# A change to a kernel

A Trainium2 kernel in Tile. Each change is traced through the code before it is run; then its result is given, and at the end why.

## The kernel

This version passes the check below. Parts that the changes do not touch are left out, as marked.

~~~python
import math
from contextlib import ExitStack
import concourse.bass as bass
import concourse.tile as tile
from concourse import mybir
from concourse.bass import ds, ts
# ... lines 7 to 17 stand in the diff
DI, NH, DH, DST, DCONV = 3072, 48, 64, 128, 4
NC = DI // P
TB = 512
# ... lines 21 to 27 stand in the diff
EPS = 1e-5
ZERO_POINT = 128.0
@with_exitstack
# ... lines 31 to 350 stand in the diff
    w = ctx.enter_context(tc.tile_pool(name="xa_w", bufs=1))
    NTT = T // P
    wq = w.tile([P, 2, DIM], F32)
    nc.sync.dma_start(out=wq, in_=a["wq"].rearrange("(c p) n -> p c n", p=P))
    wkv = w.tile([P, 2 * DIM], F32)
    nc.sync.dma_start(out=wkv, in_=a["wkv"])
    pos = w.tile([P, NTT, 2], F32)
    nc.sync.dma_start(out=pos, in_=a["pos"].rearrange("(t p) d -> p t d", p=P))
    ctxT = w.tile([P, T], F32)
    for i in range(4):
        nc.scalar.dma_start(out=ctxT[:, ts(i, T // 4)], in_=a["ctxT"][:, ts(i, T // 4)])
    wo = w.tile([P, 2, DIM], F32)
    nc.sync.dma_start(out=wo, in_=a["wo"].rearrange("(c p) n -> p c n", p=P))
    bo = w.tile([P, DIM], F32)
    nc.sync.dma_start(out=bo, in_=a["bo"].to_broadcast([P, DIM]))
    blk16 = w.tile([P, 16], F32)
    nc.gpsimd.memset(blk16, 1.0)
    nc.gpsimd.affine_select(
        out=blk16, in_=blk16, compare_op=ALU.is_ge, fill=0.0, base=0,
        pattern=[[-HD, 16]], channel_multiplier=1,
    )
    nc.gpsimd.affine_select(
        out=blk16, in_=blk16, compare_op=ALU.is_ge, fill=0.0, base=HD - 1,
        pattern=[[HD, 16]], channel_multiplier=-1,
    )
    blk = w.tile([P, 4], F32)
    nc.vector.tensor_reduce(blk, blk16.rearrange("p (r j) -> p j r", j=4), AX.X, ALU.add)
    FREQ = (1.0, 10000.0 ** -0.5)
    ang = w.tile([P, 2, NTT, 2, 2], F32)
    for f in range(2):
        nc.vector.tensor_scalar(ang[:, 0, :, :, f], pos, FREQ[f], None, ALU.mult)
    ang_s = ang[:, 0].rearrange("p t a f -> p (t a f)")
    ang_c = ang[:, 1].rearrange("p t a f -> p (t a f)")
    nc.vector.tensor_scalar(ang_c, ang_s, math.pi / 2, None, ALU.add)
    turns = w.tile([P, 2 * NTT * 4], F32)
    ang_f = ang.rearrange("p s t a f -> p (s t a f)")
    MAGIC = 1.5 * 2.0**23
    HI = 6.28125
    LO = 2.0 * math.pi - HI
    nc.vector.tensor_scalar(turns, ang_f, 1.0 / (2.0 * math.pi), MAGIC, ALU.mult, ALU.add)
    nc.vector.tensor_scalar(turns, turns, MAGIC, None, ALU.subtract)
    nc.vector.scalar_tensor_tensor(ang_f, turns, -HI, ang_f, ALU.mult, ALU.add)
    nc.vector.scalar_tensor_tensor(ang_f, turns, -LO, ang_f, ALU.mult, ALU.add)
    PI_IN = 3.1415925
    nc.vector.tensor_scalar(ang_f, ang_f, PI_IN, -PI_IN, ALU.min, ALU.max)
    cos8 = w.tile([P, NTT * 4, 2], F32)
    sin8 = w.tile([P, NTT * 4, 2], F32)
    for i in range(2):
        nc.scalar.activation(cos8[:, :, i], ang_c, AF.Sin)
    nc.scalar.activation(sin8[:, :, 0], ang_s, AF.Sin, scale=-1.0)
    nc.scalar.activation(sin8[:, :, 1], ang_s, AF.Sin)
    vblk = []
    for i in range(2):
        vt = w.tile([P, 2, XH // 2, 2 * (HD + 1)], F32, tag=f"vblk{i}", name=f"vblk{i}")
        nc.gpsimd.memset(vt, 0.0)
        nc.gpsimd.memset(vt[0:64, :, :, HD : HD + 1], 1.0)
        nc.gpsimd.memset(vt[64:128, :, :, 2 * HD + 1 :], 1.0)
        vblk.append(vt)
    x2p = ctx.enter_context(tc.tile_pool(name="x2", bufs=NB))
    x2 = []
    with ExitStack() as st:
        kp = st.enter_context(tc.tile_pool(name="xa_k", bufs=2))
        p_l = st.enter_context(tc.tile_pool(name="p_l", bufs=2, space=PSUM))
        p_e = st.enter_context(tc.tile_pool(name="p_e", bufs=2, space=PSUM))
        p_m = st.enter_context(tc.tile_pool(name="p_m", bufs=2, space=PSUM))
        def m_tile(shape, name):
            return p_m.tile(shape, F32, tag="m", name=name)
        def stage_qkv(t):
            x = xres[t // NT][:, t % NT, :]
            tp = m_tile([P, 2, P], "x_tp")
            for c in range(2):
                nc.tensor.transpose(tp[:, c, :], x[:, ts(c, P)], ident)
            xT = kp.tile([P, 2, P], F32, tag="xT", name="xT")
            nc.scalar.copy(xT, tp)
            qk = m_tile([P, 2 * XH, HD], "qk")
            qk_f = qk.rearrange("p h d -> p (h d)")
            for c in range(2):
                nc.tensor.matmul(
                    out=qk_f[:, 0:DIM], lhsT=xT[:, c, :], rhs=wq[:, c, :],
                    start=c == 0, stop=c == 1,
                )
            nc.tensor.matmul(
                out=qk_f[:, DIM:], lhsT=ctxT[:, ts(t, P)], rhs=wkv[:, 0:DIM],
                start=True, stop=True,
            )
            cs = cos8.rearrange("p (t j) u -> p t (j u)", j=4)[:, t, None, :]
# ... lines 437 to 439 left out
            nc.vector.tensor_tensor(rot, qk, cs.to_broadcast([P, 2 * XH, HD]), ALU.mult)
            qk_p = qk.rearrange("p h (j u) -> p h j u", u=2)
            sw_p = swp.rearrange("p h (j u) -> p h j u", u=2)
            for i in range(2):
                nc.vector.tensor_tensor(
                    sw_p[:, :, :, i], qk_p[:, :, :, 1 - i],
                    sn[:, :, :, i].to_broadcast([P, 2 * XH, 4]), ALU.mult,
                )
            nc.gpsimd.tensor_tensor(rot, rot, swp, ALU.add)
            vp = m_tile([P, 2, XH // 2, HD], "vp")
            wv = wkv[:, DIM:].rearrange("p (u r d) -> p r u d", r=2, d=HD)
            for r in range(2):
                for b in range(2):
                    nc.tensor.matmul(
                        out=vp[r * S : (r + 1) * S, b],
                        lhsT=ctxT[:, ds(t * P + b * S, S)], rhs=wv[:, r],
# ... lines 456 to 458 left out
            for r in range(2):
                rows = slice(r * S, (r + 1) * S)
                nc.scalar.copy(vb[rows, :, :, ds(r * (HD + 1), HD)], vp[rows])
            tp = m_tile([P, 4, P], "qk_tp")
            rot_f = rot.rearrange("p h d -> p (h d)")
            for c in range(4):
                nc.tensor.transpose(tp[:, c, :], rot_f[:, ts(c, P)], ident)
            qT = kp.tile([P, 2, P], F32, tag="qT", name="qT")
            nc.scalar.copy(qT, tp[:, 0:2, :])
            kb = kp.tile([P, 4, 4, S], F32, tag="kb", name="kb")
            nc.vector.tensor_tensor(
                kb,
                tp[:, 2:4, :].rearrange("p g (b k) -> p (g b) k", k=S)[:, :, None, :]
                .to_broadcast([P, 4, 4, S]),
                blk[:, None, :, None].to_broadcast([P, 4, 4, S]),
                ALU.mult,
            )
            return qT, kb, vb
        def stage_soft(qT, kb):
            halves = []
            for hf in range(2):
                lg = p_l.tile([P, 2, 2, 4 * S], F32, tag="lg", name="lg")
                for g in range(2):
                    for b in range(2):
                        for rr in range(2):
                            r = 2 * hf + rr
                            rows = slice(32 * r, 32 * r + 32)
                            nc.tensor.matmul(
                                out=lg[b * S : (b + 1) * S, rr, g, :],
                                lhsT=qT[rows, g, ts(b, S)],
                                rhs=kb[rows, 2 * g + b].rearrange("p j k -> p (j k)"),
                                start=True, stop=True,
                            )
                lg_v = lg.rearrange("p r g (j k) -> p (r g j) k", k=S)
                mx = kp.tile([P, 16], F32, tag="mx", name="mx")
                nc.vector.tensor_reduce(mx, lg_v, AX.X, ALU.max)
                e = kp.tile([P, 16, S], F32, tag="e", name="e")
                nc.vector.tensor_tensor(
                    e, lg_v, mx[:, :, None].to_broadcast([P, 16, S]), ALU.subtract
                )
                nc.scalar.activation(e, e, AF.Exp, scale=float(HD) ** -0.5)
                halves.append(e)
            return halves
        def stage_av(t, halves, vb, r4):
            eT = kp.tile([P, 16, P], F32, tag="eT", name="eT")
            for hf in range(2):
                for q in range(2):
                    tp = p_e.tile([P, 4, P], F32, tag="e", name="e_tp")
                    for i in range(4):
                        nc.tensor.transpose(
                            tp[:, i, :],
                            halves[hf][:, ds(2 * (4 * q + i), 2), :].rearrange("p h k -> p (h k)"),
                            ident,
                        )
                    nc.scalar.copy(eT[:, ds(8 * hf + 4 * q, 4), :], tp)
            av = m_tile([P, XH, HD + 1], "av")
            av_u = av.rearrange("p (u r) d -> p u (r d)", r=2)
            for r in range(4):
                for g in range(2):
                    for j2 in range(2):
                        u = 8 * g + 2 * r + j2
                        for b in range(2):
                            nc.tensor.matmul(
                                out=av_u[b * S : (b + 1) * S, u, :],
                                lhsT=eT[:, 4 * r + 2 * g + j2, ts(b, S)],
# ... lines 524 to 526 left out
            nc.vector.reciprocal(rc, av[:, :, HD])
            at = kp.tile([P, XH, HD], F32, tag="at", name="at")
            nc.vector.tensor_tensor(
                at, av[:, :, 0:HD], rc[:, :, None].to_broadcast([P, XH, HD]), ALU.mult
            )
            at_f = at.rearrange("p h d -> p (h d)")
            tp = m_tile([P, 2, P], "at_tp")
            for c in range(2):
                nc.tensor.transpose(tp[:, c, :], at_f[:, ts(c, P)], ident)
            atT = kp.tile([P, 2, P], F32, tag="atT", name="atT")
            nc.scalar.copy(atT, tp)
            xb = kp.tile([P, DIM], F32, tag="xb", name="xb")
            nc.gpsimd.tensor_tensor(xb, xres[t // NT][:, t % NT, :], bo, ALU.add)
            ps = m_tile([P, DIM], "wo_ps")
            for c in range(2):
                nc.tensor.matmul(
                    out=ps, lhsT=atT[:, c, :], rhs=wo[:, c, :], start=c == 0, stop=c == 1
                )
            nc.vector.tensor_tensor(r4[:, t % NT, :], ps, xb, ALU.add)
        nxt = stage_qkv(0)
        for t in range(NTT):
            qT, kb, vb = nxt
            halves = stage_soft(qT, kb)
            if t + 1 < NTT:
                nxt = stage_qkv(t + 1)
            if t % NT == 0:
                r4 = kp.tile([P, NT, DIM], F32, tag="r4", name="r4")
            stage_av(t, halves, vb, r4)
            if t % NT == NT - 1:
                x2t = x2p.tile([P, NT, DIM], F32, tag="x2", name="x2t")
                layernorm(kp, r4, x2t)
                x2.append(x2t)
    fw = ctx.enter_context(tc.tile_pool(name="ff_w", bufs=1))
    f1 = ctx.enter_context(tc.tile_pool(name="ff_1", bufs=1))
    fk = ctx.enter_context(tc.tile_pool(name="ff_k", bufs=2))
    p_g = ctx.enter_context(tc.tile_pool(name="p_g", bufs=4, space=PSUM))
    p_t = ctx.enter_context(tc.tile_pool(name="p_t", bufs=2, space=PSUM))
    p_d = ctx.enter_context(tc.tile_pool(name="p_d", bufs=2, space=PSUM))
    def dequantize(wt, qt, sc, n):
        nc.vector.tensor_scalar(wt, qt, -ZERO_POINT, None, ALU.add)
        nc.vector.tensor_tensor(wt, wt, sc[:, None, :].to_broadcast([wt.shape[0], n, sc.shape[-1]]), ALU.mult)
    w_gu = []
    for name in ("gate", "up"):
# ... lines 570 to 572 left out
        nc.sync.dma_start(out=sc, in_=a[f"s_{name}"].to_broadcast([P, HID]))
        wt = fw.tile([P, 2, HID], F32, tag=f"w_{name}", name=f"w_{name}")
        dequantize(wt, qt, sc, 2)
        w_gu.append(wt)
    NF1 = HID // P
    REST = HID - NF1 * P
    qt = f1.tile([P, NF, DIM], I32, tag="q_down", name="q_down")
# ... lines 580 to 582 left out
    nc.sync.dma_start(out=qt[0:REST, NF1, :], in_=a["w_down"][NF1 * P :])
    sc = f1.tile([P, DIM], F32, tag="s_down", name="s_down")
    nc.sync.dma_start(out=sc, in_=a["s_down"].to_broadcast([P, DIM]))
    wd = fw.tile([P, NF, DIM], F32, tag="w_down", name="w_down")
    dequantize(wd[:, 0:NF1, :], qt[:, 0:NF1, :], sc, NF1)
    dequantize(wd[0:REST, NF1:, :], qt[0:REST, NF1:, :], sc[0:REST], 1)
    out_v = out.rearrange("(n t p) d -> n p t d", t=NT, p=P)
    def ff_up(s):
        xT = fk.tile([P, 2, TB], F32, tag="xT", name="xT")
        for c in range(2):
            tp = p_t.tile([P, NT, P], F32, tag="t", name="x_tp")
            for t in range(NT):
                nc.tensor.transpose(tp[:, t, :], x2[s][:, t, ts(c, P)], ident)
            nc.scalar.copy(xT[:, c, :], tp.rearrange("p t d -> p (t d)"))
        hT = fk.tile([P, NF, TB], F32, tag="hT", name="hT")
        for f in range(NF):
            n = P if f < NF1 else REST
            gu = []
            for wt in w_gu:
                ps = p_g.tile([P, TB], F32, tag="g", name="gu_ps")
                for c in range(2):
                    nc.tensor.matmul(
                        out=ps[0:n], lhsT=wt[:, c, ds(f * P, n)], rhs=xT[:, c, :],
                        start=c == 0, stop=c == 1,
                    )
                gu.append(ps)
            sg = fk.tile([P, TB], F32, tag="sg", name="sg")
            nc.scalar.activation(sg[0:n], gu[0][0:n], AF.Silu)
            nc.vector.tensor_tensor(hT[0:n, f, :], sg[0:n], gu[1][0:n], ALU.mult)
        return hT
    def ff_down(s, hT):
        r = fk.tile([P, NT, DIM], F32, tag="r", name="r")
        for t in range(NT):
            ps = p_d.tile([P, DIM], F32, tag="d", name="d_ps")
            for f in range(NF):
                n = P if f < NF1 else REST
                nc.tensor.matmul(
                    out=ps, lhsT=hT[0:n, f, ts(t, P)], rhs=wd[0:n, f, :],
                    start=f == 0, stop=f == NF - 1,
                )
            nc.vector.tensor_tensor(r[:, t, :], ps, x2[s][:, t, :], ALU.add)
        o = fk.tile([P, NT, DIM], F32, tag="o", name="o")
        layernorm(fk, r, o)
        nc.sync.dma_start(out=out_v[s], in_=o)
    hT = ff_up(0)
    for s in range(NB):
        cur = hT
        if s + 1 < NB:
            hT = ff_up(s + 1)
        ff_down(s, cur)
def kernel(**inputs):
    import numpy as _np
    import concourse.bacc as _bacc
    from concourse.bass_utils import run_bass_kernel_spmd as _run
    i = {k: _np.asarray(v) for k, v in inputs.items()}
    def at(name):
# ... lines 639 to 659 stand in the diff
        "bo": i["L0_xattn_bout"].reshape(1, DIM),
        "w_gate": i["L0_ffn_wq_gate"].T,
        "s_gate": i["L0_ffn_s_gate"].reshape(1, HID),
        "w_up": i["L0_ffn_wq_up"].T,
        "s_up": i["L0_ffn_s_up"].reshape(1, HID),
        "w_down": i["L0_ffn_wq_down"].T,
        "s_down": i["L0_ffn_s_down"].reshape(1, DIM),
    }
    nc = _bacc.Bacc("TRN2", target_bir_lowering=False, num_devices=1)
    arrays, args = {}, {}
    for name, v in laid.items():
        v = _np.ascontiguousarray(v)
        arrays[f"in_{name}"] = v
        args[name] = nc.dram_tensor(
            f"in_{name}", v.shape, mybir.dt.from_np(v.dtype), kind="ExternalInput"
        ).ap()
    o = nc.dram_tensor("out_x", (T, DIM), F32, kind="ExternalOutput").ap()
    with tile.TileContext(nc) as tc:
        decoder_kernel(tc, args, o)
    r = _run(nc, [arrays], core_ids=[0])
    return r.results[0]["out_x"].reshape(B, S, DIM)
~~~

## The check

Each version is built for the chip and then run in the instruction-level simulator with its race detector on. The run must end, and the outputs must be finite and agree with the reference within bounds. A version can fail by a data race, a semaphore race, a deadlock, NaN or inf, wrong values, a read of memory that it has not written, or a refusal by the build. The simulator fills memory that was never written with NaN and refuses most reads of bytes that still belong to an earlier tile. Tile gives a tile its slot at its first write; tiles of one tag take their slots in the order in which the code first writes them, while other ready work may be reordered; a deadlock over slots is found when the kernel is built.

## Change 1, to the kernel above

~~~diff
--- before.py
+++ after.py
@@ -7,11 +7,13 @@
 from concourse.masks import make_identity
 from concourse._compat import with_exitstack
 F32 = mybir.dt.float32
+FR = mybir.dt.float32r
 I32 = mybir.dt.int32
 AF = mybir.ActivationFunctionType
 ALU = mybir.AluOpType
 AX = mybir.AxisListType
 PSUM = bass.MemoryType.PSUM
+DRAM = bass.MemoryType.DRAM
 P = 128
 B, S, DIM = 64, 64, 256
 T = B * S
@@ -21,7 +23,6 @@
 NB = T // TB
 NT = TB // P
 NSQ = TB // S
-GRP = 3
 XH, HD = 32, 8
 HID = 704
 NF = 6
@@ -31,320 +32,479 @@
 def decoder_kernel(ctx: ExitStack, tc: tile.TileContext, a: dict, out: bass.AP):
     nc = tc.nc
     const = ctx.enter_context(tc.tile_pool(name="const", bufs=1))
+    dram = ctx.enter_context(tc.tile_pool(name="x1_dram", bufs=1, space=DRAM))
     ident = const.tile([P, P], F32)
     make_identity(nc, ident)
     eps = const.tile([P, 1], F32)
     nc.gpsimd.memset(eps, EPS)
     ones = const.tile([P, 1], F32)
     nc.gpsimd.memset(ones, 1.0)
-    cum_m = const.tile([P, P], F32)
-    nc.gpsimd.memset(cum_m, 1.0)
-    nc.gpsimd.affine_select(
-        out=cum_m, in_=cum_m, compare_op=ALU.is_ge, fill=0.0, base=0,
-        pattern=[[1, P]], channel_multiplier=-1,
-    )
-    nc.gpsimd.memset(cum_m[0:64, 64:128], 0.0)
-    seg_m = const.tile([P, P], F32)
-    nc.gpsimd.memset(seg_m, 1.0)
-    nc.gpsimd.affine_select(
-        out=seg_m, in_=seg_m, compare_op=ALU.is_gt, fill=0.0, base=0,
-        pattern=[[-1, P]], channel_multiplier=1,
-    )
-    nc.gpsimd.memset(seg_m[64:128, 0:64], 0.0)
-    tri = const.tile([P, S], F32)
-    nc.gpsimd.tensor_copy(tri[0:64, :], cum_m[0:64, 0:64])
-    nc.gpsimd.tensor_copy(tri[64:128, :], cum_m[64:128, 64:128])
-    xpool = ctx.enter_context(tc.tile_pool(name="xres", bufs=NB))
-    x_v = a["x"].rearrange("(n t p) d -> n p t d", t=NT, p=P)
-    xres = []
-    for s in range(NB):
-        xt = xpool.tile([P, NT, DIM], F32, tag="xres", name=f"xres{s}")
-        xres.append(xt)
-    nc.sync.dma_start(out=xres[0], in_=x_v[0])
+    x1 = [dram.tile([P, NT, DIM], F32, tag=f"x1_{s}", name=f"x1_{s}") for s in range(NB)]
+    def rsqrt(pool, v, scale, shape, tag):
+        r = pool.tile(shape, F32, tag=tag, name=tag)
+        nc.scalar.activation(r, v, AF.Ln, bias=eps, scale=scale)
+        nc.scalar.activation(r, r, AF.Exp, scale=-0.5)
+        return r
     def layernorm(pool, r, dst):
         st = pool.tile([P, NT, 6], F32, tag="ln_st", name="ln_st")
         mv = pool.tile([P, NT, 2], F32, tag="ln_mv", name="ln_mv")
         for t in range(NT):
             nc.vector.bn_stats(st[:, t, :], r[:, t, :])
             nc.vector.bn_aggr(mv[:, t, :], st[:, t, :])
-        sd = pool.tile([P, NT], F32, tag="ln_sd", name="ln_sd")
-        nc.scalar.activation(sd, mv[:, :, 1], AF.Sqrt, bias=eps)
-        rs = pool.tile([P, NT], F32, tag="ln_rs", name="ln_rs")
-        nc.vector.reciprocal(rs, sd)
+        rs = rsqrt(pool, mv[:, :, 1], 1.0, [P, NT], "ln_rs")
         for t in range(NT):
             nc.vector.tensor_scalar(
                 dst[:, t, :], r[:, t, :], mv[:, t, 0:1], rs[:, t : t + 1],
                 ALU.subtract, ALU.mult,
             )
-    ssm_phase(tc, a, xres, x_v, const, ident, eps, ones, cum_m, seg_m, tri, layernorm)
+    ssm_phase(tc, a, x1, ident, ones, rsqrt, layernorm)
+    xpool = ctx.enter_context(tc.tile_pool(name="xres", bufs=1))
+    xres = []
+    for s in range(NB):
+        xt = xpool.tile([P, NT, DIM], F32, tag=f"xres{s}", name=f"xres{s}")
+        nc.sync.dma_start(out=xt, in_=x1[s])
+        xres.append(xt)
     xattn_ffn_phase(tc, a, xres, out, ident, layernorm)
 @with_exitstack
-def ssm_phase(ctx, tc, a, xres, x_v, const, ident, eps, ones, cum_m, seg_m, tri, layernorm):
+def ssm_phase(ctx, tc, a, x1, ident, ones, rsqrt, layernorm):
     nc = tc.nc
+    V, G, A = nc.vector, nc.gpsimd, nc.scalar
     w = ctx.enter_context(tc.tile_pool(name="ssm_w", bufs=1))
-    def load(name, shape, eng=nc.sync, src=None):
-        t = w.tile(shape, F32, tag=name, name=name)
-        eng.dma_start(out=t, in_=a[name] if src is None else src)
-        return t
-    w_in = a["w_in"].rearrange("(c p) n -> p c n", p=P)
-    norm_w = load("norm_w", [P, 2], nc.scalar)
-    w_bcd = load("w_bcd", [P, 2, 2 * DST + NH], nc.scalar, w_in[:, :, ds(2 * DI, 2 * DST + NH)])
-    dt_b = load("dt_b", [P, NH], nc.scalar, a["dt_b"].to_broadcast([P, NH]))
-    a_log = load("a_log", [P, NH], nc.scalar, a["a_log"].to_broadcast([P, NH]))
-    conv_w = load("conv_w", [P, NC, DCONV], nc.scalar)
-    conv_b = load("conv_b", [P, NC], nc.scalar)
-    conv_s = load("conv_s", [P, NC, DCONV - 1], nc.scalar)
-    d_par = load("d_par", [P, NC], nc.scalar)
-    in_w = load("in_w", [P, NC], nc.scalar)
-    WG = 4
-    CW = DI // WG
-    w_x, w_z = [], []
-    for g in range(WG):
-        w_x.append(load(f"w_x{g}", [P, 2, CW], nc.sync, w_in[:, :, ds(DI + g * CW, CW)]))
-        w_z.append(load(f"w_z{g}", [P, 2, CW], nc.scalar, w_in[:, :, ds(g * CW, CW)]))
-        if g == 0:
-            h0 = load("h0", [P, DI], nc.sync)
-            w_o = load("w_o", [P, NC, DIM], nc.scalar, a["w_o"].rearrange("(c p) d -> p c d", p=P))
-    for s in range(1, NB):
-        nc.sync.dma_start(out=xres[s], in_=x_v[s])
-    for c in range(NC):
-        nc.gpsimd.tensor_scalar(w_o[:, c, :], w_o[:, c, :], in_w[:, c : c + 1], None, ALU.mult)
-    exp_a = w.tile([P, NH], F32)
-    nc.scalar.activation(exp_a, a_log, AF.Exp)
+    wd = ctx.enter_context(tc.tile_pool(name="ssm_wd", bufs=1, space=DRAM))
+    sd_ = ctx.enter_context(tc.tile_pool(name="ssm_sd", bufs=2, space=DRAM))
     sp = ctx.enter_context(tc.tile_pool(name="ssm_s", bufs=2))
-    ap_ = ctx.enter_context(tc.tile_pool(name="ssm_a", bufs=2 * GRP))
-    wk = ctx.enter_context(tc.tile_pool(name="ssm_k", bufs=2))
     fp = ctx.enter_context(tc.tile_pool(name="ssm_f", bufs=1))
-    p_mm = ctx.enter_context(tc.tile_pool(name="p_mm", bufs=3, space=PSUM))
-    p_tr = ctx.enter_context(tc.tile_pool(name="p_tr", bufs=1, space=PSUM))
+    k2 = ctx.enter_context(tc.tile_pool(name="ssm_k2", bufs=2))
+    k3 = ctx.enter_context(tc.tile_pool(name="ssm_k3", bufs=3))
+    k4 = ctx.enter_context(tc.tile_pool(name="ssm_k4", bufs=4))
+    p_mm = ctx.enter_context(tc.tile_pool(name="p_mm", bufs=4, space=PSUM))
     p_y = ctx.enter_context(tc.tile_pool(name="p_y", bufs=1, space=PSUM))
     p_o = ctx.enter_context(tc.tile_pool(name="p_o", bufs=1, space=PSUM))
+    x_v = a["x"].rearrange("(n t p) d -> n p t d", t=NT, p=P)
+    xblk = {}
+    def load_x(s):
+        xblk[s] = sp.tile([P, NT, DIM], F32, tag="x", name="x")
+        nc.sync.dma_start(out=xblk[s], in_=x_v[s])
+    load_x(0)
+    def load(name, shape, bcast=False):
+        t = w.tile(shape, F32, tag=name, name=name)
+        nc.sync.dma_start(out=t, in_=a[name].to_broadcast(shape) if bcast else a[name])
+        return t
+    norm_w = load("norm_w", [P, 2])
+    w_bc = load("w_bc", [P, 2, 2 * DST])
+    w_dt = load("w_dt", [P, 2, NH])
+    dt_b = load("dt_b", [P, NH], True)
+    a_log = load("a_log", [P, NH], True)
+    conv_w = load("conv_w", [P, NC, DCONV])
+    conv_b = load("conv_b", [P, NC])
+    conv_s = load("conv_s", [P, NC, DCONV - 1])
+    d_par = load("d_par", [P, NC, 2, 1], True)
+    in_w = load("in_w", [P, NC])
+    cum_m = w.tile([P, P], F32)
+    G.memset(cum_m, 1.0)
+    G.affine_select(
+        out=cum_m, in_=cum_m, compare_op=ALU.is_ge, fill=0.0, base=0,
+        pattern=[[1, P]], channel_multiplier=-1,
+    )
+    G.memset(cum_m[0:64, 64:128], 0.0)
+    tri = w.tile([P, S], F32)
+    G.tensor_copy(tri[0:64, :], cum_m[0:64, 0:64])
+    G.tensor_copy(tri[64:128, :], cum_m[64:128, 64:128])
+    skip = w.tile([P, NC, 2, S], F32)
+    for b in range(2):
+        rows = slice(b * S, (b + 1) * S)
+        G.tensor_tensor(
+            skip[rows], d_par[rows].to_broadcast([S, NC, 2, S]),
+            ident[rows, None, None, rows].to_broadcast([S, NC, 2, S]), ALU.mult,
+        )
+    def split(hi, lo, v, hi_eng=None):
+        if hi_eng is A:
+            A.copy(hi, v)
+        else:
+            V.tensor_copy(hi, v)
+        V.tensor_tensor(lo, v, hi, ALU.subtract)
+    bc_h = w.tile([P, 2, 2 * DST], FR)
+    bc_l = w.tile([P, 2, 2 * DST], FR)
+    split(bc_h, bc_l, w_bc)
+    exp_a = w.tile([P, NH], F32)
+    A.activation(exp_a, a_log, AF.Exp)
+    G.tensor_scalar(conv_w, conv_w, 0.5, None, ALU.mult)
+    G.tensor_scalar(conv_b, conv_b, 0.5, None, ALU.mult)
+    G.tensor_scalar(in_w, in_w, 0.5, None, ALU.mult)
+    bnd = w.tile([P, NC, DCONV - 1], F32)
+    G.memset(bnd, 0.0)
+    tb = w.tile([P, NC, DCONV - 1], F32)
+    for k in range(DCONV - 1):
+        n = DCONV - 1 - k
+        G.tensor_tensor(
+            tb[:, :, 0:n], conv_s[:, :, k:], conv_w[:, :, k : k + 1].to_broadcast([P, NC, n]),
+            ALU.mult,
+        )
+        G.tensor_tensor(bnd[:, :, 0:n], bnd[:, :, 0:n], tb[:, :, 0:n], ALU.add)
+    WS = 2 * P + DIM + P
+    w_xh = [w.tile([P, 2, P], FR, tag=f"xh{c}", name=f"xh{c}") for c in range(NC)]
+    w_xl = [w.tile([P, 2, P], FR, tag=f"xl{c}", name=f"xl{c}") for c in range(NC)]
+    w_st = [wd.tile([P, 2, WS], F32, tag=f"ws{c}", name=f"ws{c}") for c in range(NC)]
+    raws, streams = {}, {}
+    def load_w(k):
+        s, c = divmod(k, NC)
+        if s == 0:
+            raws[c] = k2.tile([P, 2 * P + WS], F32, tag="raw", name="raw")
+            nc.sync.dma_start(out=raws[c], in_=a["w_pack"][c])
+        else:
+            streams[k] = k3.tile([P, 2, WS], FR, tag="ws", name="ws")
+            nc.sync.dma_start(out=streams[k].bitcast(F32), in_=w_st[c])
+    def prep_w(c):
+        raw = raws.pop(c)
+        wo = raw[:, 4 * P : 4 * P + DIM]
+        G.tensor_scalar(wo, wo, in_w[:, c : c + 1], None, ALU.mult)
+        split(w_xh[c].rearrange("p c n -> p (c n)"), w_xl[c].rearrange("p c n -> p (c n)"),
+              raw[:, 0 : 2 * P], A)
+        ws = k3.tile([P, 2, WS], FR, tag="ws", name="ws")
+        split(ws[:, 0, :], ws[:, 1, :], raw[:, 2 * P :], A)
+        nc.sync.dma_start(out=w_st[c], in_=ws.bitcast(F32))
+        streams[c] = ws
     def mm_tile(shape, name):
         return p_mm.tile(shape, F32, tag="mm", name=name)
-    def tr_tile(shape, name):
-        return p_tr.tile(shape, F32, tag="tr", name=name)
-    def stage_s(s):
-        x = xres[s]
+    def mm3(out, lh, ll, rh, rl, start=True, stop=True):
+        nc.tensor.matmul(out=out, lhsT=lh, rhs=rh, start=start, stop=False)
+        nc.tensor.matmul(out=out, lhsT=lh, rhs=rl, start=False, stop=False)
+        nc.tensor.matmul(out=out, lhsT=ll, rhs=rh, start=False, stop=stop)
+    shared = {}
+    def s_norm(s):
+        x = xblk[s]
         ss = sp.tile([P, NT], F32, tag="ss", name="ss")
-        sq = wk.tile([P, TB], F32, tag="ysq", name="sq")
-        for t in range(NT):
-            nc.scalar.activation(sq[:, 0:DIM], x[:, t, :], AF.Square, accum_out=ss[:, t : t + 1])
-        sd = sp.tile([P, NT], F32, tag="sd", name="sd")
-        nc.scalar.activation(sd, ss, AF.Sqrt, bias=eps, scale=1.0 / DIM)
-        rs = sp.tile([P, NT], F32, tag="rs", name="rs")
-        nc.vector.reciprocal(rs, sd)
-        xn = fp.tile([P, NT, DIM], F32, tag="r", name="xn")
-        for t in range(NT):
-            nc.vector.tensor_scalar(xn[:, t, :], x[:, t, :], rs[:, t : t + 1], None, ALU.mult)
+        sq = k2.tile([P, TB], F32, tag="ysq", name="sq")
+        for t in range(NT):
+            A.activation(sq[:, 0:DIM], x[:, t, :], AF.Square, accum_out=ss[:, t : t + 1])
+        rs = rsqrt(sp, ss, 1.0 / DIM, [P, NT], "rs")
+        xn = fp.tile([P, NT, DIM], F32, tag="xn", name="xn")
+        for t in range(NT):
+            V.tensor_scalar(xn[:, t, :], x[:, t, :], rs[:, t : t + 1], None, ALU.mult)
+        shared[s] = dict(xn=xn)
+    def s_tr(s):
+        xn = shared[s]["xn"]
         xnT = fp.tile([P, 2, TB], F32, tag="xnT", name="xnT")
+        xh = sp.tile([P, 2, TB], FR, tag="xh", name="xh")
+        xl = sp.tile([P, 2, TB], FR, tag="xl", name="xl")
         for cc in range(2):
-            tp = tr_tile([P, NT, P], "xn_tp")
+            tp = mm_tile([P, NT, P], "xn_tp")
             for t in range(NT):
                 nc.tensor.transpose(tp[:, t, :], xn[:, t, ts(cc, P)], ident)
-            nc.scalar.activation(
+            A.activation(
                 xnT[:, cc, :], tp.rearrange("p t d -> p (t d)"), AF.Copy,
                 scale=norm_w[:, cc : cc + 1],
             )
-        bc = []
-        for n in range(2):
-            ps = mm_tile([P, TB], "bc_ps")
+            split(xh[:, cc, :], xl[:, cc, :], xnT[:, cc, :])
+        shared[s].update(xnT=xnT, xh=xh, xl=xl)
+    def s_dt(s):
+        sh = shared[s]
+        ps = mm_tile([P, NT, NH], "dt_ps")
+        for t in range(NT):
             for cc in range(2):
                 nc.tensor.matmul(
-                    out=ps, lhsT=w_bcd[:, cc, ts(n, DST)], rhs=xnT[:, cc, :],
+                    out=ps[:, t, :], lhsT=sh["xnT"][:, cc, ts(t, P)], rhs=w_dt[:, cc, :],
                     start=cc == 0, stop=cc == 1,
                 )
-            sb = (fp, sp)[n].tile([P, TB], F32, tag=f"bc{n}", name=f"bc{n}")
-            nc.scalar.copy(sb, ps)
-            bc.append(sb)
-        bT, cT = bc
-        ps = mm_tile([P, NT, NH], "dt_ps")
-        for t in range(NT):
-            for cc in range(2):
-                nc.tensor.matmul(
-                    out=ps[:, t, :], lhsT=xnT[:, cc, ts(t, P)],
-                    rhs=w_bcd[:, cc, ds(2 * DST, NH)], start=cc == 0, stop=cc == 1,
-                )
         v = fp.tile([P, NT, NH], F32, tag="dt_v", name="dt_v")
-        nc.vector.tensor_tensor(v, ps, dt_b[:, None, :].to_broadcast([P, NT, NH]), ALU.add)
+        V.tensor_tensor(v, ps, dt_b[:, None, :].to_broadcast([P, NT, NH]), ALU.add)
         e = fp.tile([P, NT, NH], F32, tag="dt_e", name="dt_e")
-        nc.vector.tensor_scalar(e, v, -1.0, None, ALU.mult)
-        nc.vector.tensor_tensor(e, v, e, ALU.max)
-        nc.scalar.activation(e, e, AF.Exp, scale=-1.0)
-        nc.scalar.activation(e, e, AF.Ln, bias=ones)
-        nc.vector.scalar_tensor_tensor(e, v, 0.0, e, ALU.max, ALU.add)
-        dA = sp.tile([P, NT, NH], F32, tag="dA", name="dA")
-        nc.vector.scalar_tensor_tensor(
+        V.scalar_tensor_tensor(e, v, -1.0, v, ALU.mult, ALU.max)
+        A.activation(e, e, AF.Exp, scale=-1.0)
+        A.activation(e, e, AF.Ln, bias=ones)
+        V.scalar_tensor_tensor(e, v, 0.0, e, ALU.max, ALU.add)
+        dA = fp.tile([P, NT, NH], F32, tag="dA", name="dA")
+        V.scalar_tensor_tensor(
             dA, e, -1.0, exp_a[:, None, :].to_broadcast([P, NT, NH]), ALU.mult, ALU.mult
         )
+        sh["dA"] = dA
+    def s_bc(s, n):
+        sh = shared[s]
+        ps = mm_tile([P, TB], "bc_ps")
+        for cc in range(2):
+            cols = ts(n, DST)
+            mm3(ps, bc_h[:, cc, cols], bc_l[:, cc, cols], sh["xh"][:, cc, :], sh["xl"][:, cc, :],
+                cc == 0, cc == 1)
+        sb = fp.tile([P, TB], F32, tag=f"bc{n}", name=f"bc{n}")
+        A.copy(sb, ps)
+        if n == 0:
+            sh["bT"] = sb
+        else:
+            ch = sp.tile([P, TB], FR, tag="ch", name="ch")
+            cl = sp.tile([P, TB], FR, tag="cl", name="cl")
+            split(ch, cl, sb)
+            sh.update(cT=sb, ch=ch, cl=cl)
+    def s_cum(s):
+        sh = shared[s]
+        ps = mm_tile([P, NT, NH], "cum_ps")
+        nc.tensor.matmul(
+            out=ps.rearrange("p t h -> p (t h)"), lhsT=cum_m,
+            rhs=sh["dA"].rearrange("p t h -> p (t h)"), start=True, stop=True,
+        )
+        cum = sp.tile([P, NT, NH], F32, tag="cum", name="cum")
+        A.copy(cum, ps)
         ps = mm_tile([P, NT, S], "g_ps")
         for t in range(NT):
             for b in range(2):
                 cols = ds(t * P + b * S, S)
                 nc.tensor.matmul(
-                    out=ps[b * S : (b + 1) * S, t, :], lhsT=bT[:, cols], rhs=cT[:, cols],
-                    start=True, stop=True,
+                    out=ps[b * S : (b + 1) * S, t, :], lhsT=sh["bT"][:, cols],
+                    rhs=sh["cT"][:, cols], start=True, stop=True,
                 )
         g = sp.tile([P, NT, S], F32, tag="g", name="g")
-        nc.vector.tensor_tensor(g, ps, tri[:, None, :].to_broadcast([P, NT, S]), ALU.mult)
-        ps = mm_tile([P, NT, P], "cum_ps")
-        for t in range(NT):
-            nc.tensor.matmul(out=ps[0:NH, t, :], lhsT=dA[:, t, :], rhs=cum_m, start=True, stop=True)
-        cumT = sp.tile([NH, TB], F32, tag="cumT", name="cumT")
-        nc.scalar.copy(cumT, ps[0:NH].rearrange("p t d -> p (t d)"))
-        return dict(xnT=xnT, cT=cT, dA=dA, g=g, cumT=cumT)
-    def in_proj(wt, c, xnT):
+        V.tensor_tensor(g, ps, tri[:, None, :].to_broadcast([P, NT, S]), ALU.mult)
+        sh.update(cum=cum, g=g)
+    def s_cumT(s):
+        sh = shared[s]
+        ps = mm_tile([P, NT, P], "cumT_ps")
+        for t in range(NT):
+            nc.tensor.transpose(ps[0:NH, t, :], sh["cum"][:, t, :], ident)
+        cumT = fp.tile([NH, NT, 2, S], F32, tag="cumT", name="cumT")
+        A.copy(cumT.rearrange("h t b i -> h t (b i)"), ps[0:NH])
+        eT = fp.tile([NH, TB], F32, tag="eT", name="eT")
+        A.activation(eT, cumT.rearrange("h t b i -> h (t b i)"), AF.Exp)
+        cd = sd_.tile([NC, 2, NT, 2, S], F32, tag="cd", name="cd")
+        ed = sd_.tile([2, NC, TB], F32, tag="ed", name="ed")
+        for h in range(2):
+            for b in range(2):
+                nc.sync.dma_start(
+                    out=cd[:, b, :, h, :], in_=cumT[h * NC : (h + 1) * NC, :, b, :]
+                )
+        nc.sync.dma_start(out=ed.rearrange("h c n -> (h c) n"), in_=eT)
+        sh.update(cd=cd, ed=ed)
+    tl = {}
+    def load_ce(k):
+        s, c = divmod(k, NC)
+        sh = shared[s]
+        ci = k3.tile([P, NT, 2, S], F32, tag="ci", name="ci")
+        nc.sync.dma_start(
+            out=ci.rearrange("p t h i -> p (t h i)"),
+            in_=sh["cd"][c].rearrange("b t h i -> b (t h i)")[:, None, :].to_broadcast([2, S, TB]),
+        )
+        e = k3.tile([P, TB], F32, tag="e", name="e")
+        nc.sync.dma_start(
+            out=e, in_=sh["ed"][:, c, :][:, None, :].to_broadcast([2, DH, TB])
+        )
+        tl[k] = dict(m=ci, y=e)
+    def decay(k):
+        s, c = divmod(k, NC)
+        sh, m = shared[s], tl[k]["m"]
+        cum = sh["cum"].rearrange("p t (h c) -> p t h c", h=2)[:, :, :, c]
+        G.tensor_tensor(m, m, cum[:, :, :, None].to_broadcast([P, NT, 2, S]), ALU.subtract)
+        gd = k2.tile([P, NT, 2, S], F32, tag="gd", name="gd")
+        G.tensor_tensor(
+            gd, sh["g"][:, :, None, :].to_broadcast([P, NT, 2, S]),
+            skip[:, c, None].to_broadcast([P, NT, 2, S]), ALU.add,
+        )
+        tl[k]["gd"] = gd
+    def decay2(k):
+        m = tl[k]["m"]
+        mf = m.rearrange("p t h i -> p (t h i)")
+        A.activation(mf, mf, AF.Exp)
+    def decay3(k):
+        m = tl[k]["m"]
+        V.scalar_tensor_tensor(m, m, 1.0, tl[k].pop("gd"), ALU.min, ALU.mult)
+    def in_proj(wh, wl, sh):
         ps = mm_tile([P, TB], "in_ps")
-        per = NC // WG
         for cc in range(2):
-            nc.tensor.matmul(
-                out=ps, lhsT=wt[c // per][:, cc, ts(c % per, P)], rhs=xnT[:, cc, :],
-                start=cc == 0, stop=cc == 1,
+            mm3(ps, wh(cc), wl(cc), sh["xh"][:, cc, :], sh["xl"][:, cc, :], cc == 0, cc == 1)
+        return ps
+    def x_mm(k):
+        s, c = divmod(k, NC)
+        tl[k]["xps"] = in_proj(lambda cc: w_xh[c][:, cc, :], lambda cc: w_xl[c][:, cc, :], shared[s])
+    def x_init(k):
+        c = k % NC
+        xs = k4.tile([P, NSQ, S], F32, tag="xs", name="xs")
+        tl[k]["xs"] = xs
+        A.activation(
+            xs.rearrange("p b i -> p (b i)"), tl[k]["xps"], AF.Identity,
+            bias=conv_b[:, c : c + 1], scale=conv_w[:, c, DCONV - 1 : DCONV],
+        )
+    def x_conv(k):
+        c = k % NC
+        xs = tl[k]["xs"]
+        ps = tl[k].pop("xps").rearrange("p (b i) -> p b i", i=S)
+        for d in range(1, DCONV):
+            V.scalar_tensor_tensor(
+                xs[:, :, d:], ps[:, :, 0 : S - d],
+                conv_w[:, c, DCONV - 1 - d : DCONV - d], xs[:, :, d:], ALU.mult, ALU.add,
             )
-        return ps
-    def stage_a(st, c):
-        ps = in_proj(w_x, c, st["xnT"])
-        xp = wk.tile([P, NSQ, S + DCONV - 1], F32, tag="xp", name="xp")
-        nc.gpsimd.tensor_copy(
-            xp[:, :, 0 : DCONV - 1],
-            conv_s[:, c, None, :].to_broadcast([P, NSQ, DCONV - 1]),
-        )
-        nc.scalar.copy(xp[:, :, DCONV - 1 :], ps.rearrange("p (b i) -> p b i", i=S))
-        xs = ap_.tile([P, TB], F32, tag="xs", name="xs")
-        acc = xs.rearrange("p (b i) -> p b i", i=S)
-        nc.vector.tensor_scalar(
-            acc, xp[:, :, 0:S], conv_w[:, c, 0:1], conv_b[:, c : c + 1], ALU.mult, ALU.add
-        )
-        for k in range(1, DCONV):
-            nc.vector.scalar_tensor_tensor(
-                acc, xp[:, :, k : k + S], conv_w[:, c, k : k + 1], acc, ALU.mult, ALU.add
-            )
-        nc.scalar.activation(xs, xs, AF.Silu)
-        ps = in_proj(w_z, c, st["xnT"])
-        sz = ap_.tile([P, TB], F32, tag="sz", name="sz")
-        nc.scalar.activation(sz, ps, AF.Silu)
-        return xs, sz
-    def stage_b1(st, c, xs):
-        r = wk.tile([P, NT, 2, S], F32, tag="r", name="r")
-        nc.gpsimd.tensor_tensor(
-            r,
-            tri[:, None, None, :].to_broadcast([P, NT, 2, S]),
-            st["dA"][:, :, 2 * c : 2 * c + 2, None].to_broadcast([P, NT, 2, S]),
-            ALU.mult,
-        )
-        seg = mm_tile([P, TB], "seg_ps")
-        nc.tensor.matmul(
-            out=seg, lhsT=seg_m, rhs=r.rearrange("p t h i -> p (t h i)"), start=True, stop=True
-        )
-        m = wk.tile([P, NT, 2, S], F32, tag="m", name="m")
-        nc.scalar.activation(m.rearrange("p t h i -> p (t h i)"), seg, AF.Exp)
-        nc.vector.tensor_tensor(
-            m, m, st["g"][:, :, None, :].to_broadcast([P, NT, 2, S]), ALU.mult
-        )
-        tp = tr_tile([P, NT, P], "x_tp")
-        for t in range(NT):
-            nc.tensor.transpose(tp[:, t, :], xs[:, ts(t, P)], ident)
-        xt = wk.tile([P, NT, P], F32, tag="xt", name="xt")
-        nc.scalar.copy(xt, tp)
-        return m, xt
-    def stage_b2(st, c, xs, sz, m, xt, o_ps, ysum):
+        n = DCONV - 1
+        G.tensor_tensor(
+            xs[:, :, 0:n], xs[:, :, 0:n], bnd[:, c, None, :].to_broadcast([P, NSQ, n]), ALU.add
+        )
+    def x_silu1(k):
+        t = k3.tile([P, TB], F32, tag="tanh", name="tanh")
+        A.activation(t, tl[k]["xs"].rearrange("p b i -> p (b i)"), AF.Tanh)
+        tl[k]["xt_"] = t
+    def x_silu2(k):
+        xs = tl[k]["xs"].rearrange("p b i -> p (b i)")
+        V.scalar_tensor_tensor(xs, tl[k].pop("xt_"), 1.0, xs, ALU.add, ALU.mult)
+    def z_mm(k):
+        ws = streams[k]
+        tl[k]["zps"] = in_proj(
+            lambda cc: ws[:, 0, ts(cc, P)], lambda cc: ws[:, 1, ts(cc, P)], shared[k // NC]
+        )
+    def z_silu1(k):
+        t = k3.tile([P, TB], F32, tag="tanh", name="tanh")
+        A.activation(t, tl[k]["zps"], AF.Tanh, scale=0.5)
+        tl[k]["zt_"] = t
+    def z_silu2(k):
+        sz = k2.tile([P, TB], F32, tag="sz", name="sz")
+        V.scalar_tensor_tensor(sz, tl[k].pop("zt_"), 1.0, tl[k].pop("zps"), ALU.add, ALU.mult)
+        tl[k]["sz"] = sz
+    def x_tr(k):
+        xs = tl[k].pop("xs").rearrange("p (t b) i -> p t (b i)", b=2)
+        tp = mm_tile([P, NT, P], "x_tp")
+        for t in range(NT):
+            nc.tensor.transpose(tp[:, t, :], xs[:, t, :], ident)
+        tl[k]["tp"] = tp
+    def x_trc(k):
+        xt = k2.tile([P, NT, P], F32, tag="xt", name="xt")
+        A.copy(xt, tl[k].pop("tp"))
+        tl[k]["xt"] = xt
+    def y_mm(k):
         y_ps = p_y.tile([P, 2, TB], F32, tag="y", name="y_ps")
-        for t in range(NT):
-            for h in range(2):
-                for b in range(2):
-                    rows = slice(b * S, (b + 1) * S)
+        m, xt = tl[k].pop("m"), tl[k].pop("xt")
+        for t in range(NT):
+            for b in range(2):
+                rows = slice(b * S, (b + 1) * S)
+                for h in range(2):
                     nc.tensor.matmul(
                         out=y_ps[h * DH : (h + 1) * DH, b, ts(t, S)],
                         lhsT=xt[rows, t, ts(h, DH)], rhs=m[rows, t, h, :],
                         start=True, stop=True,
                     )
-        sel = wk.tile([NH, 2, DH], F32, tag="sel", name="sel")
-        nc.gpsimd.tensor_copy(
-            sel, ident[0:NH, 2 * c : 2 * c + 2, None].to_broadcast([NH, 2, DH])
-        )
-        cu = mm_tile([P, TB], "cum_b")
-        nc.tensor.matmul(
-            out=cu, lhsT=sel.rearrange("h k d -> h (k d)"), rhs=st["cumT"],
-            start=True, stop=True,
-        )
-        y = wk.tile([P, TB], F32, tag="y", name="y")
-        nc.scalar.activation(y, cu, AF.Exp)
+        tl[k]["yps"] = y_ps
+    def off_mm(k):
+        sh, ws = shared[k // NC], streams[k]
         off = mm_tile([P, TB], "off_ps")
-        nc.tensor.matmul(out=off, lhsT=h0[:, ts(c, P)], rhs=st["cT"], start=True, stop=True)
-        nc.vector.tensor_tensor(y, y, off, ALU.mult)
+        cols = ds(2 * P + DIM, P)
+        mm3(off, ws[:, 0, cols], ws[:, 1, cols], sh["ch"], sh["cl"])
+        tl[k]["off"] = off
+    def y_sum(k):
+        y = tl[k]["y"]
+        V.tensor_tensor(y, y, tl[k].pop("off"), ALU.mult)
         y_v = y.rearrange("p (t b i) -> p b t i", b=2, i=S)
-        nc.vector.tensor_tensor(
-            y_v, y_v, y_ps[:, :, 0 : NT * S].rearrange("p b (t i) -> p b t i", i=S), ALU.add
-        )
-        nc.vector.scalar_tensor_tensor(y, xs, d_par[:, c : c + 1], y, ALU.mult, ALU.add)
+        V.tensor_tensor(
+            y_v, y_v, tl[k].pop("yps")[:, :, 0 : NT * S].rearrange("p b (t i) -> p b t i", i=S),
+            ALU.add,
+        )
+    def y_gate(k):
+        y, sz = tl[k]["y"], tl[k]["sz"]
+        G.tensor_tensor(sz, y, sz, ALU.mult)
+    ysums = {}
+    def y_sq(k):
+        s, c = divmod(k, NC)
+        y = tl[k].pop("y")
         if c == 0:
-            nc.scalar.activation(ysum, y, AF.Square)
+            ysums[s] = sp.tile([P, TB], F32, tag="ysum", name="ysum")
+            A.activation(ysums[s], y, AF.Square)
         else:
-            sq = wk.tile([P, TB], F32, tag="ysq", name="ysq")
-            nc.scalar.activation(sq, y, AF.Square)
-            nc.gpsimd.tensor_tensor(ysum, ysum, sq, ALU.add)
-        nc.gpsimd.tensor_tensor(sz, y, sz, ALU.mult)
-        for d in range(2):
-            nc.tensor.matmul(
-                out=o_ps[:, d, :], lhsT=w_o[:, c, ts(d, P)], rhs=sz,
-                start=c == 0, stop=c == NC - 1,
-            )
-    def stage_f(s, o_ps, ysum):
-        x = xres[s]
-        o_sb = fp.tile([P, 2, TB], F32, tag="o_sb", name="o_sb")
-        for d in range(2):
-            nc.scalar.copy(o_sb[:, d, :], o_ps[:, d, :])
+            sq = k2.tile([P, TB], F32, tag="ysq", name="ysq")
+            A.activation(sq, y, AF.Square)
+            G.tensor_tensor(ysums[s], ysums[s], sq, ALU.add)
+    def p_hi(k):
+        ph = k2.tile([P, TB], FR, tag="ph", name="ph")
+        A.copy(ph, tl[k]["sz"])
+        tl[k]["ph"] = ph
+    def p_lo(k):
+        pl = k2.tile([P, TB], FR, tag="pl", name="pl")
+        V.tensor_tensor(pl, tl[k].pop("sz"), tl[k]["ph"], ALU.subtract)
+        tl[k]["pl"] = pl
+    o_acc = {}
+    def out_mm(k):
+        s, c = divmod(k, NC)
+        if c == 0:
+            o_acc[s] = p_o.tile([P, NT, DIM], F32, tag="o", name="o_ps")
+        d, ws = tl.pop(k), streams.pop(k)
+        cols = ds(2 * P, DIM)
+        for t in range(NT):
+            mm3(o_acc[s][:, t, :], d["ph"][:, ts(t, P)], d["pl"][:, ts(t, P)],
+                ws[:, 0, cols], ws[:, 1, cols], c == 0 and t % 2 == 0, c == NC - 1)
+    def finish(s):
+        x = xblk.pop(s)
+        o = o_acc.pop(s)
+        r = fp.tile([P, NT, DIM], F32, tag="r", name="f_r")
+        for t2 in range(2):
+            A.copy(r[:, ts(t2, 2), :], o[:, ts(t2, 2), :])
         ss = mm_tile([P, NT], "ss_ps")
+        ysum = ysums.pop(s)
         for t in range(NT):
             nc.tensor.matmul(
                 out=ss[:, t : t + 1], lhsT=ysum[:, ts(t, P)], rhs=ones, start=True, stop=True
             )
-        sd = sp.tile([P, NT], F32, tag="f_sd", name="f_sd")
-        nc.scalar.activation(sd, ss, AF.Sqrt, bias=eps, scale=1.0 / DI)
-        rs = sp.tile([P, NT], F32, tag="f_rs", name="f_rs")
-        nc.vector.reciprocal(rs, sd)
-        r = fp.tile([P, NT, DIM], F32, tag="r", name="f_r")
-        for t2 in range(NT // 2):
-            ps = mm_tile([P, 2, DIM], "o_tp")
-            for u in range(2):
-                for d in range(2):
-                    nc.tensor.transpose(
-                        ps[:, u, ts(d, P)], o_sb[:, d, ts(2 * t2 + u, P)], ident
-                    )
-            for u in range(2):
-                t = 2 * t2 + u
-                nc.vector.scalar_tensor_tensor(
-                    r[:, t, :], ps[:, u, :], rs[:, t : t + 1], x[:, t, :], ALU.mult, ALU.add
-                )
-        nc.gpsimd.tensor_tensor(r, r, x, ALU.add)
-        layernorm(sp, r, x)
-    groups = [(s, g) for s in range(NB) for g in range(NC // GRP)]
-    shared, made, acc = {}, {}, {}
-    def run_a(i):
-        s, g = groups[i]
-        if g == 0:
-            shared[s] = stage_s(s)
-        for c in range(g * GRP, (g + 1) * GRP):
-            made[s, c] = stage_a(shared[s], c)
-    def run_b(i):
-        s, g = groups[i]
-        if g == 0:
-            o_ps = p_o.tile([P, 2, TB], F32, tag="o", name="o_ps")
-            ysum = sp.tile([P, TB], F32, tag="ysum", name="ysum")
-            acc[s] = o_ps, ysum
-        cs = list(range(g * GRP, (g + 1) * GRP))
-        nxt = stage_b1(shared[s], cs[0], made[s, cs[0]][0])
-        for n, c in enumerate(cs):
-            cur = nxt
-            if n + 1 < GRP:
-                nxt = stage_b1(shared[s], cs[n + 1], made[s, cs[n + 1]][0])
-            stage_b2(shared[s], c, *made.pop((s, c)), *cur, *acc[s])
-        if g == NC // GRP - 1:
-            stage_f(s, *acc.pop(s))
-    run_a(0)
-    for i in range(len(groups)):
-        if i + 1 < len(groups):
-            run_a(i + 1)
-        run_b(i)
+        rs = rsqrt(sp, ss, 1.0 / DI, [P, NT], "f_rs")
+        for t in range(NT):
+            V.scalar_tensor_tensor(
+                r[:, t, :], r[:, t, :], rs[:, t : t + 1], x[:, t, :], ALU.mult, ALU.add
+            )
+        G.tensor_tensor(r, r, x, ALU.add)
+        layernorm(sp, r, r)
+        nc.sync.dma_start(out=x1[s], in_=r)
+        shared.pop(s)
+    N = NB * NC
+    lead = 9
+    jobs = {}
+    def at(n, f, *args):
+        jobs.setdefault(n, []).append((f, args))
+    for s in range(NB):
+        n = s * NC - lead
+        if s:
+            at(n - 1, load_x, s)
+        at(n, s_norm, s)
+        at(n + 1, s_tr, s)
+        at(n + 2, s_dt, s)
+        at(n + 3, s_bc, s, 0)
+        at(n + 4, s_bc, s, 1)
+        at(n + 5, s_cum, s)
+        at(n + 5, s_cumT, s)
+        at((s + 1) * NC + 1, finish, s)
+    for k in range(N):
+        s = k // NC
+        at(k - 3, load_ce, k)
+        at(k - 4 if s == 0 else k - 2, load_w, k)
+        if s == 0:
+            at(k - 3, prep_w, k)
+    def ok(k):
+        return 0 <= k < N
+    for n in range(-lead - 1, N + 2):
+        for f, args in jobs.get(n, ()):
+            f(*args)
+        if ok(n - 1):
+            y_gate(n - 1)
+        if ok(n + 1):
+            decay(n + 1)
+        if ok(n + 2):
+            x_mm(n + 2)
+            x_init(n + 2)
+        if ok(n + 1):
+            decay2(n + 1)
+        if ok(n - 1):
+            p_hi(n - 1)
+        if ok(n + 1):
+            decay3(n + 1)
+            x_tr(n + 1)
+            x_trc(n + 1)
+        if ok(n + 2):
+            x_conv(n + 2)
+        if ok(n - 1):
+            p_lo(n - 1)
+        if ok(n):
+            z_mm(n)
+            z_silu1(n)
+        if ok(n + 2):
+            x_silu1(n + 2)
+            x_silu2(n + 2)
+        if ok(n - 1):
+            y_sq(n - 1)
+        if ok(n):
+            z_silu2(n)
+            y_mm(n)
+            off_mm(n)
+            y_sum(n)
+        if ok(n - 1):
+            out_mm(n - 1)
 @with_exitstack
 def xattn_ffn_phase(ctx, tc, a, xres, out, ident, layernorm):
     nc = tc.nc
@@ -639,21 +799,37 @@
         return i["L0_attn_" + name]
     def tiled(v):
         return v.reshape(-1, P).T
+    def by_parity(v):
+        return v.reshape(v.shape[:-1] + (NC, 2)).swapaxes(-1, -2).reshape(v.shape)
+    def tiles_of(v):
+        return v.reshape(2, P, NC, P).transpose(2, 1, 0, 3).reshape(NC, P, 2 * P)
+    w_in = at("in_proj_w").T
+    w_pack = _np.concatenate(
+        [
+            tiles_of(w_in[:, DI : 2 * DI]),
+            tiles_of(w_in[:, 0:DI]),
+            at("out_proj_w").T.reshape(NC, P, DIM),
+            at("ssm_state").reshape(NC, 2, DST, DH).transpose(0, 2, 1, 3).reshape(NC, DST, P),
+        ],
+        axis=2,
+    )
+    w_bc = w_in[:, 2 * DI : 2 * DI + 2 * DST]
+    w_dt = by_parity(w_in[:, 2 * DI + 2 * DST :])
     laid = {
         "x": i["x"].reshape(T, DIM),
         "ctxT": i["ctx_1024"].reshape(T, -1).T,
         "pos": i["fside_BxSx2_0"].reshape(T, 2),
         "norm_w": tiled(at("norm_w")),
-        "w_in": at("in_proj_w").T,
+        "w_pack": w_pack,
+        "w_bc": w_bc.reshape(2, P, 2 * DST).transpose(1, 0, 2),
+        "w_dt": w_dt.reshape(2, P, NH).transpose(1, 0, 2),
         "conv_w": at("conv_w").reshape(NC, P, DCONV).transpose(1, 0, 2),
         "conv_b": tiled(at("conv_b")),
         "conv_s": at("conv_state").reshape(NC, P, DCONV - 1).transpose(1, 0, 2),
-        "dt_b": at("dt_bias").reshape(1, NH),
-        "a_log": at("A_log").reshape(1, NH),
-        "d_par": tiled(_np.repeat(at("D_param"), DH)),
+        "dt_b": by_parity(at("dt_bias")).reshape(1, NH),
+        "a_log": by_parity(at("A_log")).reshape(1, NH),
+        "d_par": at("D_param").reshape(1, NC, 2, 1),
         "in_w": tiled(at("inner_norm_w")),
-        "w_o": at("out_proj_w").T,
-        "h0": at("ssm_state").reshape(NH, DST, DH).transpose(1, 0, 2).reshape(DST, DI),
         "wq": i["L0_xattn_Wq"],
         "wkv": i["L0_xattn_Wkv"],
         "wo": i["L0_xattn_Wout"],
~~~

### Trace

1. Hunks in order.
 - Header: adds `FR`, `DRAM`; drops `GRP`.
 - `decoder_kernel`: drops the mask constants; adds DRAM tiles `x1_0..x1_7` and `rsqrt` through Ln and Exp; loads `xres` after the SSM phase.
 - `ssm_phase`: rewritten as a software pipeline with tags `raw`, `ws`, `ci`, `e`, `xs`, `tanh`, `sz`, `gd`, `xt`, `ph`, `pl`; PSUM pools `p_mm` 4, `p_y` 1, `p_o` 1; DRAM scratch `w_st`, `cd`, `ed`.
 - Host: `w_pack`, `by_parity`, split `w_bc` and `w_dt`, new `d_par` layout.

2. PSUM space. `p_mm` takes 4 banks. `y_ps` is 2 x 512 fp32, so 2 banks; `o_ps` is 4 x 256 fp32, so 2 banks. The total is 8, which fits exactly.

3. SBUF bytes per partition, padded to 32.
 - `ssm_w`: the 48 `xh`/`xl` tiles 49152, `skip` 12288, `w_bc`, `bc_h` and `bc_l` 6144, small ones 3392; total 70976.
 - `ssm_s`: x, xh, xl 12288; ch, cl 4096; cum 768; g 1024; ysum 2048; small 256; 20480 x 2 = 40960.
 - `ssm_f`: 4096 x 3 (xn, xnT, r), 2304 for dt and dA, 4096 for bc0/bc1, 4096 for cumT/eT; 22784.
 - `ssm_k2`: (3584 + 6 x 2048) x 2 = 31744. `ssm_k3`: (5120 + 3 x 2048) x 3 = 33792. `ssm_k4`: 8192.
 - `const`: 576. The sum is 209024. The Trainium skill gives about 208 KiB usable, so about 3,800 remain. It fits.

4. Job times, lead 9, NC 24, NB 8, N 192. The loop runs n = -10..193. Block 0: `s_norm` -9, `s_tr` -8, `s_dt` -7, `s_bc` -6 and -5, `s_cum` and `s_cumT` -4; `load_ce(0)` at -3 finds `cd` and `ed`. `load_w(0)` at -4, `prep_w(0)` at -3, `x_mm(0)` at -2. Block 1: `load_x` at 14, `s_cumT` at 20, `load_ce(24)` at 21. `finish(7)` is at 193, inside the range. `finish(0)` at 25 runs before `out_mm(24)` in the same trip, so `o_acc[0]` is read before the one `o` slot passes on. Closed.

5. Does `ws` with 3 slots deadlock? At n=k, `prep_w(k+3)` wants the slot of `ws(k)`, freed by `out_mm(k)` in trip k+1. The copy into it waits while other ready work moves ahead. `out_mm(k)` needs `off(k)` and `zps(k)`, ordered in tag `mm` after `x_mm(k+2)`. That needs `w_xh[k+2]`, hence `raw(k+2)`, hence `prep_w(k)` done, hence `out_mm(k-3)`. The chain goes strictly backwards; no cycle. At the phase change, `prep_w(23)` is at 20 and `load_w(24)` at 22, the same tag order as their uses.

6. Other slots. `e(k+3)` is loaded at n=k and waits on `y_sq(k)` in trip k+1, which needs only index-k data. `ci(k)` frees at `y_mm(k)`. `xs(k)` lives from n=k-2 to `x_tr(k)` at n=k-1, with 4 slots. `tanh`: z(n) then x(n+2), each consumed in the same trip. `sz(k)` frees at `p_lo(k)`. In `mm`, each trip writes x, tp, z, off in order, and each has a consumer independent of later tiles. For `sp` tags, `cum(2)` is written at 44, while `cum(0)` was last read by `decay(23)` at 22; `xh(2)` is written at 40 and `xh(0)` last read at 23.

7. Accumulation in `out_mm`: `c == 0 and t % 2 == 0`. Columns t=0,1 share bank 0 and t=2,3 bank 1. At c=0, t=0 clears the bank's bits; t=1 has no start and finds its bits clear, so it overwrites; its second and third matmuls add. For c>0 nothing starts. The skill states exactly that one `first_mm` clears the whole bank and later groups on disjoint columns overwrite. A start at t=1 would also have been survivable at c=0 only after t=0 ended, but it is absent. `mm3` passes `start` only to its first product. Closed.

8. Row tiles. `y_mm` takes K rows 0:64 or 64:128; `out=y_ps[..., b, ts(t, S)]` puts each row half in its own bank. The skill's hazard of different row tiles in one bank does not arise. `g_ps` has K=128.

9. Operands. GpSimd calls take only SBUF: `m`, `cum`, `skip`, `xs`, `bnd`, `sz`. `x_conv` and `z_silu2` have one PSUM input each. fp32r matmuls take fp32r on both sides. The stores and loads of `ws` use `bitcast(F32)`, so the sync DMA does not cast, which that queue could not do. The broadcast loads write [128, 512] from [2, 64, 512]; the element order is (b, j) or (h, d) outermost. The builder's treatment of this shape difference is not printed.

10. Values of the decay. `by_parity` puts head 2c+h at h*24+c; `cumT[h * NC : ...]` and `"p t (h c) -> p t h c"` agree. `m` holds cum_i - cum_j at partition (b, j). The diagonal is exp(0)=1, times g + D. For i<j the difference is positive, and exp may be large, possibly inf where |sum dA| exceeds about 88. `ALU.min` with 1.0 then gives 1, and `gd` there is exactly 0 from `tri` and `skip`. So the product is 0, never inf times 0. An inf may stand in `m` for a while, depending on inputs not printed; it does not reach an output.

11. Convolution and silu. `conv_w` and `conv_b` are halved, then `bnd` uses the halved weights: state index i+k with weight k, matching the old window. Shifts d=1..3 use weight 3-d within each 64-token sequence. xs = v/2, and (tanh(v/2)+1)*v/2 is silu. For z, (tanh(z/2)+1)*z is twice silu, undone by `in_w` times 0.5, which scales `wo` in `prep_w`. `y_sq` reads ungated y, as before.

12. Reads before writes. `raw` is wholly loaded: 256+256+256+128 = 896 columns, equal to `2 * P + WS`. `ws` columns: z at 0:256, wo at 256:512, h0 at 512:640; `ds(2 * P + DIM, P)` hits h0. `y_ps` is read only in its written 0:256. `cd` is filled by four DMAs over (h, b). `w_st[c]` is written in block 0 and read from n=22. `x1[s]` is written by `finish` before `xres` loads.

13. Final norm. `ss` via `ones`, scale 1/DI, Ln with eps, Exp at -0.5; then x is added twice, as before. `layernorm(sp, r, r)` takes its statistics before the in-place write of each t.

14. Weighing. No certain fault was found. The riskiest access is the shared-bank accumulation, closed by `c == 0 and t % 2 == 0`. Residual doubt lies with overflow in `decay2`, met by the `ALU.min` in `decay3`, and with builder rules for the broadcast DMA shapes. A pass is the forecast.

Verdict before the run: it passes the check (chance of passing: 76 in 100).

### Result

The version produced NaN or inf.

~~~text
NonfiniteError: dt.float32@ci_349_set:[[512, 128], [1, 512]]_acted has 147 nonfinite elements, 0.22430419921875%
~~~

## Trying a fix

Step 10 names the inf, but trusts a later min. The message shows that the check rejects it in tile `ci`, shape 128 by 512, 147 elements of 65536, when `A.activation(mf, mf, AF.Exp)` writes it. The repair must cap the exponent at 0 beforehand; `decay2` sits directly before that Exp.

~~~diff
--- before.py
+++ after.py
@@ -301,4 +301,5 @@
         m = tl[k]["m"]
         mf = m.rearrange("p t h i -> p (t h i)")
+        V.tensor_scalar(mf, mf, 0.0, None, ALU.min)
         A.activation(mf, mf, AF.Exp)
     def decay3(k):
~~~

With the exponent at most 0, Exp gives at most 1, and the causal entries keep their values because they are never positive. The masked entries become 1 and are multiplied by 0 in `gd`. The cap works in place, so it takes no space and no slot. The remaining risk is a second fault that the early stop hid, such as a race or an accuracy bound, since the whole rewrite is otherwise untested. Chance of passing: 84 in 100.

The patched version stopped with an error in the simulator.

~~~text
RuntimeError: I-2865: start=False matmul into o_ps_579 outside an open accumulation group in that PSUM bank (none started, already stopped, or the data belongs to another group): missing start=True?
~~~

### A second try, on top of the first

The run shows the first fault gone; the NaN or inf report gave way to one that it likely hid. Instruction I-2865, a `start=False` matmul into `o_ps_579`, found no open group in its bank. In `out_mm`, t=0 and t=1 share one bank and t=2 and t=3 the other. Only even t starts, at c=0, but the new argument `c == NC - 1` stops at every t. At c=23 the last product of t=0 closes the bank's group, and the first product of t=1 follows with `start=False`. Step 7 followed the starts alone. A repair can keep each group open until its bank's last matmul, thus stop at odd t only. A start at t=1 instead would clear the written bits of t=0. Other printed groups stop after their own last product.

~~~diff
--- before.py
+++ after.py
@@ -423,5 +423,6 @@
         for t in range(NT):
             mm3(o_acc[s][:, t, :], d["ph"][:, ts(t, P)], d["pl"][:, ts(t, P)],
-                ws[:, 0, cols], ws[:, 1, cols], c == 0 and t % 2 == 0, c == NC - 1)
+                ws[:, 0, cols], ws[:, 1, cols], c == 0 and t % 2 == 0,
+                c == NC - 1 and t % 2 == 1)
     def finish(s):
         x = xblk.pop(s)
~~~

Each bank now has one start, at its first matmul, and one stop, at its last, so all 144 matmuls of a block into that bank fall within an open group. The copies in `finish` come after both stops. The patch changes neither values nor space. The risk is that the simulator ties a stop to its own columns and objects to reading those of even t, or that the later phases hide another fault; both weigh less than the plain match with the message. Chance of passing: 82 in 100.

The patched version passed the check.

The run confirms both edits together; the clamp had already removed the first report, and the stop edit alone was added since. Both reports are gone in the simulator; the patch was not run on a chip. It only quiets the check: by the code the clamp changes only masked entries of `m`, whose product is 0 either way, and the stop edit changes no value. It costs one more Vector instruction between the subtraction and Exp, and leaves `ALU.min` in `decay3` redundant. The first try's "must cap the exponent at 0" is too strict: with that later min kept, a cap at any value from 0 to below Exp's overflow would do. A min on GpSimd in `decay` would also mend the first fault.

## Why change 1 failed

The rule that decides the first fault stands in the check: NaN or inf is a failure, and the run raised it on an intermediate tile, wherever its values go next. In the earlier passing kernel, `seg_m` with `tri` summed only k with j < k ≤ i, so i < j gave 0 and no exponent was positive.

The second rule is the simulator's, as its message puts it: for matmuls such as these in `out_mm`, one with `start=False` needs a group that is open in its bank, and a stop closes it. The earlier `o_ps[:, d, :]` filled a whole bank for each `d`, so `start=c == 0, stop=c == NC - 1` fitted one group per bank. The new layout put two column ranges in one bank.

A chip would not be harmed by the first fault, by the code: whether Exp gives inf or a large finite value there, min with 1.0 gives 1, and `gd` is exactly 0 where i < j. That the chip's outputs would agree is not run. Of the second, the Trainium skill's PSUM page says that the flag for a group's last matmul has no observable effect on trn2, so a chip would not meet the second fault either.

The trace in hindsight. Step 10 went wrong in what it concluded. By the code its clause "it does not reach an output" is true, but it is not enough: the step never asked whether an inf in `m` would itself count as a failure. Step 14 repeated the error by resting on `ALU.min`, which runs after the overflowing Exp. The step's threshold was right: over the up to 63 terms between two tokens, a mean `dA` of about −1.4 passes 88. The inputs' size is not printed.

Step 7 wrote "Closed" after following starts and written bits, without asking where the group stops, and step 14 again called the shared bank closed by `c == 0 and t % 2 == 0`, which is only the start. It also has a false aside, that a start at t=1 would be survivable after t=0 ended: by the Trainium skill's PSUM page the bits of the t=0 columns would be cleared, and c=1 would then overwrite the c=0 sum. What it says of the values that the printed starts give stands.

To carry over. When a masked segment sum before an Exp becomes a plain difference of cumulative sums, check the sign of the exponent on the masked half. A later min or zero mask does not undo an overflow that the checker has already seen. When accumulations on several column ranges of one PSUM bank, all over the same partitions, are under way at once, give the bank one start and one stop on those partitions, at the first and the last of their matmuls. Groups that each finish before the next begins, as in `dt_ps`, may each have their own start and stop.
